# A change to a kernel

A Trainium2 kernel in raw Bass. Each change is traced through the code before it is run; then its result is given, and at the end why.

## The inputs

From the reference program:

~~~python
kernel_name = 'mk_decoder_preln_d1_seqx_r4_6c532a'
~~~

The reference program's inputs, by name, type and shape:

~~~text
x: float32 [16, 128, 512]
ctx_2048: float32 [16, 128, 512]
L0_attn_w_qkv: float32 [512, 1536]
L0_attn_w_proj: float32 [512, 512]
L0_xattn_w: float32 [512]
L0_xattn_u: float32 [512]
L0_ffn_Wg: float32 [8, 512]
L0_ffn_W1: float32 [8, 352, 512]
L0_ffn_W2: float32 [8, 352, 512]
L0_ffn_W3: float32 [8, 512, 352]
~~~

## The kernel

This version passes the check below. Parts that the changes do not touch are left out, as marked.

~~~python
from contextlib import ExitStack
import concourse.bass as bass
from concourse import mybir
F32 = mybir.dt.float32
F32R = mybir.dt.float32r
U32 = mybir.dt.uint32
I32 = mybir.dt.int32
ALU = mybir.AluOpType
ACT = mybir.ActivationFunctionType
AX_X = mybir.AxisListType.X
P = 128
D = 512
KD = D // P
H = 16
HD = D // H
HB = P // HD
NEG = -1e38
EPS = 1e-5
E = 8
FH = 352
KF = 3
W12 = KD * 2 * FH
WE = W12 + KF * D
NS = 40
WH = WE // 2
SCALE = float(HD) ** -0.5
CONSTS = [("ident", P), ("cos", HD), ("sin", HD), ("iota", P), ("tri", P), ("ones", P), ("mask", P),
          ("thr", 15), ("tok", 32), ("spare", 1)]
def wait_prev(eng, sem, n):
    if isinstance(n, int) and n <= 0:
        return
    eng.wait_ge(sem, n)
def decoder(nc, x, ctxT, w_qkv, w_proj, wkv_wu, wgT, w_moe, consts, x3_dram, out):
    B = x.shape[0] // P
    with ExitStack() as ctx:
        def sb(name, shape, dt=F32):
            return ctx.enter_context(nc.sbuf_tensor(name, shape, dt))
        def ps(name, shape):
            return ctx.enter_context(nc.psum_tensor(name, shape, F32))
        def sem(name):
            return ctx.enter_context(nc.semaphore(name))
        t0 = ps("t0", [P, D])
        vp = ps("vp", [P, D])
        qk_ps = ps("qk_ps", [P, 2, D])
        tp = ps("tp", [P, 2, D])
        so = ps("so", [P, 2, D])
        xres = sb("xres", [P, B, D])
        wbig = sb("wbig", [P, 4 * WE], F32R)
        q3 = KD * 3 * D
        wqkv_hi = wbig[:, 0:q3].rearrange("p (k n) -> p k n", k=KD)
        wqkv_lo = wbig[:, q3:2 * q3].rearrange("p (k n) -> p k n", k=KD)
        wproj_hi = wbig[:, 2 * q3:2 * q3 + KD * D].rearrange("p (k n) -> p k n", k=KD)
        wproj_lo = wbig[:, 2 * q3 + KD * D:2 * q3 + 2 * KD * D].rearrange("p (k n) -> p k n", k=KD)
        wexp = wbig[:].rearrange("p (b s n) -> p b s n", b=2, s=2)
        wraw = sb("wraw", [P, WE])
        cst = sb("cst", [P, consts.shape[1]])
        rot = wraw[:, 0:2 * D].rearrange("p (w n) -> p w n", w=2)
        qk = wraw[:, 2 * D:4 * D].rearrange("p (w n) -> p w n", w=2)
        at = {}
        off = 0
# ... lines 61 to 103 left out
        mv3 = sb("mv3", [P, 2])
        bst3 = sb("bst3", [P, 6])
        rstd3 = sb("rstd3", [P, 2])
        eps_c = sb("eps_c", [P, 1])
        hold = sb("hold", [P, 1])
        x3n = sb("x3n", [P, D])
        scratch = sb("scratch", [P, 4 * 2048])
        wqkv_raw = scratch[:, 0:KD * 3 * D].rearrange("p (k n) -> p k n", k=KD)
        wproj_raw = scratch[:, KD * 3 * D:].rearrange("p (k n) -> p k n", k=KD)
        prob = scratch[:, 0:2048].rearrange("p (h n) -> p h n", h=H)
        probT = scratch[:, 2048:4096].rearrange("p (h n) -> p h n", h=H)
        relu = scratch[:, 4096:6144].rearrange("p (s n) -> p s n", s=4)
        ez = scratch[:, 6144:8192].rearrange("p (s n) -> p s n", s=4)
        apq = relu[:, 0:2]
        x3T = relu[:, 2]
        hsb = qT[:].rearrange("p k n -> p (k n)")[:, 0:KF * P]
        gsb = kT[:, 0:FH]
        ea = kk
        names = """const_in w_tab_in wg_in stats1 mean1 lnv1 rstd1_ok xn_ok xnT_ps xhi xlo q_ps k_ps v_ps
        rope_a rope_b rope_c qk_ok ropeq_read ropek_read v_ok qT_ps kT_ps qT_ok kb_ok zero_ok s_ps
        mx_ok nb_ok exp_ok pt_ps pt_ok pv_ps rinv_ok o_ok oT_ps ohi olo proj_ps x1_ok st2 mv2_ok
        ln2 rs2 kn_ok knT_ps kT_ok vT_in ev_ok tab_ok om_ok kk_ok dm_ok rla rlb ea_ok ez_ok p_ok q_ok ap_ok
        nd_ok lnd rd_ok y_ok yT_ps x2_ok st3 mv3_ok ln3 rs3 x3_ok x3_out ones_ok wsplit_act wsplit_dve
        out_done wraw_in wlo_ok whi_ok x2_out spare_out x3T_ps x3T_ok sc_ps sc_ok top_ok oh_ok
        ds_ok e12_ok rk_ps sl_ok sel_ok inv_ps tab_set step m_idg m_xg m_xT m_xhi m_xlo m_gu m_silu m_h m_hT
        m_hhi m_hlo m_y m_yok m_sc held held_x held_y""".split()
        s = {n: sem(n) for n in names}
        x_in = [sem(f"x_in{g}") for g in range(4)]
        wq_in = [sem(f"wq_in{k}") for k in range(KD)]
        wp_in = sem("wp_in")
        groups = [(0, 1), (1, 4), (4, 10), (10, B)]
        block = ctx.enter_context(nc.Block())
        def schedule(eng, body):
            for i in range(5):
                body(i, True, i >= 1, i >= 2, i >= 3, i >= 4)
            with eng.Fori(5, B) as i:
                body(i, True, True, True, True, True)
            for i in range(B, B + 4):
                body(i, False, i < B + 1, i < B + 2, i < B + 3, True)
        def slots(eng, body):
            n = eng.value_load(nslot[0:1, 0:1], min_val=E - 3, max_val=NS - 4) + 3
            for k in range(3):
                body(k, True, k >= 1, k >= 2)
            with eng.Fori(3, n) as k:
                body(k, True, True, True)
            body(n, False, True, True)
            body(n + 1, False, False, True)
        def split_next(eng, k, rest):
            code = eng.value_load(tab[0:1, 1, bass.ds(k - 2, 1)], min_val=8, max_val=8 * E + 7)
            for half in range(2):
                with eng.If((code >> half) & 1 == 1):
                    other = (code >> 2) & 1
                    nxt = code >> 3
                    a = half * WH
                    hi = wexp[:, bass.ds(other, 1), 0, a:a + WH].rearrange("p o n -> p (o n)")
                    lo = wexp[:, bass.ds(other, 1), 1, a:a + WH].rearrange("p o n -> p (o n)")
                    if rest:
                        eng.wait_ge(s["whi_ok"], 2 * nxt + half + 1)
                        nc.vector.tensor_tensor(lo, wraw[:, a:a + WH], hi.bitcast(F32), ALU.subtract).then_inc(s["wlo_ok"], 1)
                    else:
                        if half == 0:
                            wait_prev(eng, s["m_y"], k - 2)
                            eng.wait_ge(s["wraw_in"], 16 * (nxt + 1))
                        nc.scalar.activation(hi, wraw[:, a:a + WH], ACT.Copy).then_inc(s["whi_ok"], 1)
        sel_p = wexp[:, 1].rearrange("p s n -> p (s n)")[:, 0:2 * B * P].rearrange("p (a n) -> p a n", n=P)
        sel_v = wexp[:, 1].rearrange("p s n -> p (s n)")[:, 2 * B * P:2 * B * (P + 3 * NS)].rearrange(
            "p (a v n) -> p a v n", v=3, n=NS)
        pos = [0]
        def tmp(*shape):
            n = 1
            for d in shape:
                n *= d
            a = scratch[:, pos[0]:pos[0] + n]
            pos[0] += n
            if len(shape) == 1:
                return a
            names = "abcd"[:len(shape)]
            return a.rearrange(f"p ({' '.join(names)}) -> p {' '.join(names)}", **dict(zip(names, shape)))
        top8, idx8 = tmp(B, 8), tmp(B, 8).bitcast(U32)
        ds12, e12 = tmp(B), tmp(B)
        idxf, oh = tmp(2, B), tmp(2, B, E)
        picked3 = tmp(B, E)
        picked = picked3.rearrange("p b e -> p (b e)")
        vals = tmp(2 * B, 3)
        @block.gpsimd
        def _(pool):
            def rotate(i, A, Bs, U, C, Ds):
                e = i - 4
                if Ds:
                    pool.wait_ge(s["rd_ok"], e + 1)
                    wait_prev(pool, s["yT_ps"], e)
                    nc.gpsimd.tensor_tensor(yT[:], apq[:, 0, :], rden[:], ALU.mult).then_inc(s["y_ok"], 1)
                if A:
                    for w, read in enumerate(("ropeq_read", "ropek_read")):
                        pool.wait_ge(s["rope_a"], 2 * i + w + 1)
                        pool.wait_ge(s[read], 2 * i + 2)
                        nc.gpsimd.tensor_tensor(qk[:, w, :], qk[:, w, :], rot[:, w, :], ALU.add).then_inc(s["qk_ok"], 1)
            schedule(pool, rotate)
            pool.wait_ge(s["x3_out"], 16 * B)
            pool.wait_ge(s["x2_out"], 16 * B)
            pool.wait_ge(s["spare_out"], 32)
            pool.wait_ge(s["tab_set"], 1)
            nc.gpsimd.memset(holdp[:], 0.0).then_inc(s["held"], 1)
            pool.wait_ge(s["held"], 1)
            def gather():
                nc.gpsimd.indirect_dma_start(xn[:], None, x3_dram, bass.IndirectOffsetOnAxis(ap=idg[:], axis=0)).then_inc(s["m_xg"], 16)
            pool.wait_ge(s["m_idg"], 1)
            gather()
            def carry(c, sem):
                nc.gpsimd.tensor_tensor(holdp[:, c:c + 1], holdp[:, 2:3], holdp[:, 2:3], ALU.add).then_inc(sem, 1)
            def moe(k, X, M1, M2):
                if X:
                    wait_prev(pool, s["held_x"], k)
                    pool.wait_ge(s["m_idg"], k + 2)
                    carry(0, s["held_x"])
                    gather()
                if M2:
                    wait_prev(pool, s["held_y"], k - 2)
                    pool.wait_ge(s["m_yok"], k - 1)
                    carry(1, s["held_y"])
                    nc.gpsimd.indirect_dma_start(out, bass.IndirectOffsetOnAxis(ap=ids_out[:], axis=0), o_sb[:], None,
                                                 compute_op=ALU.add).then_inc(s["m_sc"], 16)
            slots(pool, moe)
            n = pool.value_load(nslot[0:1, 0:1], min_val=E - 3, max_val=NS - 4) + 3
            pool.wait_ge(s["m_sc"], 16 * n)
            pool.wait_ge(s["m_xg"], 16 * (n + 1))
        @block.sync
        def _(sp):
            sp.dma_start(cst[:], consts).then_inc(s["const_in"], 16)
            xv = x.rearrange("(b t) d -> t b d", t=P)
            sp.dma_start(xres[:, 0:1, :], xv[:, 0:1, :]).then_inc(x_in[0], 16)
            for k in range(KD):
                sp.dma_start(wqkv_raw[:, k, :], w_qkv[k * P:(k + 1) * P, :]).then_inc(wq_in[k], 16)
            sp.dma_start(wproj_raw, w_proj.rearrange("(k p) n -> p k n", p=P)).then_inc(wp_in, 16)
            sp.dma_start(wg_sb[:], wgT).then_inc(s["wg_in"], 16)
            sp.dma_start(wu_in[:], wkv_wu).then_inc(s["w_tab_in"], 16)
            for g, (a, b) in enumerate(groups[1:]):
                sp.dma_start(xres[:, a:b, :], xv[:, a:b, :]).then_inc(x_in[g + 1], 16)
            sp.wait_ge(s["zero_ok"], 1)
            sp.dma_start(x3_dram[B * P:B * P + P, :], o_sb[:]).then_inc(s["spare_out"], 16)
            sp.dma_start(out[B * P:B * P + P, :], o_sb[:]).then_inc(s["spare_out"], 16)
            def body(i, A, Bs, U, C, Ds):
                if C:
                    c = i - 3
                    wait_prev(sp, s["ev_ok"], c)
                    sp.dma_start(vT[:].rearrange("p (k t) -> p k t", k=KD), ctxT[bass.ds(c, 1)].rearrange("o p k t -> p (o k) t")).then_inc(s["vT_in"], 16)
                if Ds:
                    e = i - 4
                    sp.wait_ge(s["x2_ok"], e + 1)
                    sp.dma_start(out[bass.ds(e * P, P), :], xres[:, bass.ds(e, 1), :].rearrange("p o n -> p (o n)")).then_inc(s["x2_out"], 16)
                    sp.wait_ge(s["x3_ok"], e + 1)
                    sp.dma_start(x3_dram[bass.ds(e * P, P), :], x3n[:]).then_inc(s["x3_out"], 16)
            schedule(sp, body)
            sp.wait_ge(s["kT_ps"], B)
            for e in range(E):
                wait_prev(sp, s["wlo_ok"], 2 * e)
                sp.dma_start(wraw[:], w_moe[e]).then_inc(s["wraw_in"], 16)
            sp.wait_ge(s["x2_out"], 16 * B)
            sp.wait_ge(s["x3_out"], 16 * B)
        @block.tensor
        def _(pe):
            def three(dst, k, hi, lo, w_hi, w_lo, first, last):
                pe.matmul(dst, hi[:, k, :], w_hi, start=first, stop=False)
                pe.matmul(dst, hi[:, k, :], w_lo, start=False, stop=False)
                return pe.matmul(dst, lo[:, k, :], w_hi, start=False, stop=last)
            def turn(dst, src):
                for k in range(KD):
                    mm = pe.transpose(dst[:, k * P:(k + 1) * P], src[:, k * P:(k + 1) * P], idm)
                return mm
            def project(dst, hi, lo, w_hi, w_lo, a):
                for k in range(KD):
                    mm = three(dst, k, hi, lo, w_hi[:, k, a:a + D], w_lo[:, k, a:a + D], k == 0, k == KD - 1)
                return mm
            pe.wait_ge(s["const_in"], 16)
            def body(i, A, Bs, U, C, Ds):
                t, u, c, e = i - 1, i - 2, i - 3, i - 4
                def score(j):
                    pe.matmul(so[:, j % 2, :], qT[:, j, :], kblk[:, j].rearrange("p r n -> p (r n)"),
                              start=True, stop=True).then_inc(s["s_ps"], 1)
                def turn_prob(j):
                    pe.wait_ge(s["exp_ok"], 4 * t + j + 1)
                    for r in range(HB):
                        mm = pe.transpose(tp[:, j % 2, r * P:(r + 1) * P], prob[:, HB * j + r, :], idm)
                    mm.then_inc(s["pt_ps"], 1)
                def pv(j):
                    for r in range(HB):
                        h = HB * j + r
                        a = (h % 8) * (HD + 1)
                        mm = pe.matmul(so[:, h // 8, a:a + HD + 1], probT[:, h, :], vext[:, h, :], start=True, stop=True)
                    mm.then_inc(s["pv_ps"], 1)
                if C:
                    pe.wait_ge(s["kn_ok"], c + 1)
                    if isinstance(i, int) and i <= 4:
                        pe.wait_ge(s["xlo"], i)
                    else:
                        pe.wait_ge(s["sc_ok"], e)
                    turn(t0[:], kn).then_inc(s["knT_ps"], 1)
                if Bs:
# ... lines 302 to 305 left out
                if Bs:
                    if isinstance(i, int) and i <= 2:
                        wait_prev(pe, s["v_ok"], t)
                    else:
                        pe.wait_ge(s["x1_ok"], i - 2)
                    project(vp[:], xnT_hi, xnT_lo, wqkv_hi, wqkv_lo, 2 * D).then_inc(s["v_ps"], 1)
                if A:
                    pe.wait_ge(s["xn_ok"], i + 1)
                    if C:
                        pe.wait_ge(s["kT_ok"], c + 1)
                    else:
                        wait_prev(pe, s["xlo"], i)
                    turn(t0[:], xn).then_inc(s["xnT_ps"], 1)
# ... lines 319 to 324 left out
                if U:
                    pe.wait_ge(s["o_ok"], 2 * u + 2)
                    if Bs:
                        pe.wait_ge(s["v_ok"], t + 1)
                    else:
                        pe.wait_ge(s["x1_ok"], u)
                    turn(vp[:], o_sb).then_inc(s["oT_ps"], 1)
                if A:
                    if isinstance(i, int) and i == 0:
                        pe.wait_ge(s["wsplit_dve"], KD)
                        pe.wait_ge(s["wsplit_act"], KD)
# ... lines 336 to 346 left out
                if Ds:
# ... lines 348 to 350 left out
                    elif C:
                        pe.wait_ge(s["kT_ok"], c + 1)
                    else:
                        pe.wait_ge(s["sc_ok"], e)
                    turn(t0[:], yT).then_inc(s["yT_ps"], 1)
                if U:
                    if isinstance(i, int) and i == 2:
                        pe.wait_ge(s["wsplit_dve"], KD + 1)
                        pe.wait_ge(s["wsplit_act"], KD + 1)
# ... lines 360 to 364 left out
                for k in range(KD):
                    if A:
                        mm = three(qk_ps[:, 1, :], k, xnT_hi, xnT_lo, wqkv_hi[:, k, D:2 * D], wqkv_lo[:, k, D:2 * D],
                                   k == 0, k == KD - 1)
                        if k == KD - 1:
                            mm.then_inc(s["k_ps"], 1)
                    if Bs and k < 2:
                        if k == 0:
                            pe.wait_ge(s["exp_ok"], 4 * t + 3)
# ... lines 374 to 380 left out
                if Ds:
                    pe.wait_ge(s["x3_ok"], e + 1)
                    turn(t0[:], x3n).then_inc(s["x3T_ps"], 1)
                if Bs:
                    pe.wait_ge(s["pt_ok"], 4 * t + 3)
                    pv(2)
                if Ds:
                    if isinstance(i, int) and i == 4:
                        pe.wait_ge(s["wg_in"], 16)
                    pe.wait_ge(s["x3T_ok"], e + 1)
                    for k in range(KD):
                        mm = pe.matmul(t0[:, 0:E], x3T[:, k * P:(k + 1) * P], wg_sb[:, k, :], start=k == 0, stop=k == KD - 1)
                    mm.then_inc(s["sc_ps"], 1)
                if Bs:
                    pe.wait_ge(s["pt_ok"], 4 * t + 4)
                    pv(3)
            schedule(pe, body)
            pe.wait_ge(s["oh_ok"], 3)
            pe.matmul(t0[:, 0:P], at["tri"], picked, start=True, stop=True)
            pe.matmul(t0[:, P:2 * P], at["ones"], picked, start=True, stop=True).then_inc(s["rk_ps"], 1)
            pe.wait_ge(s["sel_ok"], 2)
            for a in range(2 * B):
                mm = pe.matmul(vp[:, 0:3 * NS], sel_p[:, a, :], sel_v[:, a].rearrange("p v n -> p (v n)"),
                               start=a == 0, stop=a == 2 * B - 1)
            mm.then_inc(s["inv_ps"], 1)
            pe.wait_ge(s["tab_set"], 1)
            def moe(k, X, M1, M2):
                if M1 or M2:
                    code = pe.value_load(tab[0:1, 0, bass.ds(k - 1, 1)], min_val=2, max_val=2 * E + 3)
                    par2 = code & 1
                    need = code >> 1
                    par1 = (need + 1) & 1
                if M2:
                    pe.wait_ge(s["m_h"], k - 1)
                    wait_prev(pe, s["m_hlo"], k - 2)
                    for f in range(KF):
                        n = min(P, FH - f * P)
                        mm = pe.transpose(vp[0:n, f * P:(f + 1) * P], hsb[:, f * P:f * P + n], idm)
                    mm.then_inc(s["m_hT"], 1)
                if X:
                    pe.wait_ge(s["m_xg"], 16 * (k + 1))
                    wait_prev(pe, s["m_xlo"], k)
                    turn(t0[:], xn).then_inc(s["m_xT"], 1)
                if M1:
                    pe.wait_ge(s["wlo_ok"], 2 * need)
                    pe.wait_ge(s["m_xlo"], k)
                    wait_prev(pe, s["m_h"], k - 1)
                    for g in range(2):
                        for f in range(KD):
                            a = f * 2 * FH + g * FH
                            w_hi = wexp[:, bass.ds(par1, 1), 0, a:a + FH].rearrange("p o n -> p (o n)")
                            w_lo = wexp[:, bass.ds(par1, 1), 1, a:a + FH].rearrange("p o n -> p (o n)")
                            mm = three(qk_ps[:, g, 0:FH], f, xnT_hi, xnT_lo, w_hi, w_lo, f == 0, f == KD - 1)
                    mm.then_inc(s["m_gu"], 1)
                if M2:
                    pe.wait_ge(s["m_hlo"], k - 1)
                    wait_prev(pe, s["m_yok"], k - 2)
                    for f in range(KF):
                        n = min(P, FH - f * P)
                        a = W12 + f * D
                        w_hi = wexp[0:n, bass.ds(par2, 1), 0, a:a + D].rearrange("p o n -> p (o n)")
                        w_lo = wexp[0:n, bass.ds(par2, 1), 1, a:a + D].rearrange("p o n -> p (o n)")
                        mm = three(tp[:, 0, :], f, oT_hi[0:n], oT_lo[0:n], w_hi, w_lo, f == 0, f == KF - 1)
                    mm.then_inc(s["m_y"], 1)
            slots(pe, moe)
        @block.scalar
        def _(act):
            nc.scalar.preload_act_table_set("natural_log_exp_and_others")
            for k in range(KD):
                act.wait_ge(wq_in[k], 16)
                nc.scalar.activation(wqkv_hi[:, k, :], wqkv_raw[:, k, :], ACT.Copy).then_inc(s["wsplit_act"], 1)
            act.wait_ge(wp_in, 16)
            nc.scalar.activation(wproj_hi, wproj_raw, ACT.Copy).then_inc(s["wsplit_act"], 1)
            for g, (a, b) in enumerate(groups):
                act.wait_ge(s["mean1"], b)
# ... lines 456 to 458 left out
            def body(i, A, Bs, U, C, Ds):
                t, u, c, e = i - 1, i - 2, i - 3, i - 4
                def exps(j):
                    act.wait_ge(s["nb_ok"], 4 * t + j + 1)
                    wait_prev(act, s["pt_ps"], 4 * t + j - 3 if not isinstance(t, int) or t > 0 else 0)
                    for r in range(HB):
                        h = HB * j + r
                        a = nc.scalar.activation(prob[:, h, :], so[:, j % 2, r * P:(r + 1) * P], ACT.Exp,
                                                 bias=nb[:, h:h + 1], scale=SCALE)
                    a.then_inc(s["exp_ok"], 1)
                def take_prob(j):
                    act.wait_ge(s["pt_ps"], 4 * t + j + 1)
                    wait_prev(act, s["pv_ps"], 4 * t if not isinstance(t, int) or t > 0 else 0)
                    nc.scalar.activation(probT[:, HB * j:HB * j + HB, :].rearrange("p h n -> p (h n)"),
                                         tp[:, j % 2, :], ACT.Copy).then_inc(s["pt_ok"], 1)
                if C:
                    act.wait_ge(s["knT_ps"], c + 1)
                    wait_prev(act, s["kk_ok"], c)
                    nc.scalar.activation(kT[:], t0[:], ACT.Copy).then_inc(s["kT_ok"], 1)
                if Bs:
                    act.wait_ge(s["kT_ps"], t + 1)
                    if isinstance(i, int) and i == 1:
                        act.wait_ge(s["zero_ok"], 1)
                    for r in range(HB):
                        nc.scalar.activation(kblk[HD * r:HD * r + HD, :, r, :],
                                             tp[HD * r:HD * r + HD, 1, :].rearrange("p (k n) -> p k n", k=KD),
                                             ACT.Copy).then_inc(s["kb_ok"], 1)
                if Bs:
                    act.wait_ge(s["v_ps"], t + 1)
                    wait_prev(act, s["pv_ps"], 4 * t)
                    nc.scalar.activation(vext[:, :, 0:HD], vp[:].rearrange("p (h d) -> p h d", h=H),
                                         ACT.Copy).then_inc(s["v_ok"], 1)
                if A:
                    act.wait_ge(s["xnT_ps"], i + 1)
                    wait_prev(act, s["v_ps"], i)
                    nc.scalar.activation(xnT_hi[:].rearrange("p k n -> p (k n)"), t0[:], ACT.Copy).then_inc(s["xhi"], 1)
                if C:
                    act.wait_ge(s["dm_ok"], c + 1)
# ... lines 497 to 502 left out
                if U:
                    act.wait_ge(s["oT_ps"], u + 1)
                    wait_prev(act, s["proj_ps"], u)
                    nc.scalar.activation(oT_hi[:].rearrange("p k n -> p (k n)"), vp[:], ACT.Copy).then_inc(s["ohi"], 1)
                if C:
                    wait_prev(act, s["sc_ps"], c - 1)
                    nc.scalar.activation(relu[:, 2:4, :], kk[:], ACT.Relu).then_inc(s["rlb"], 1)
                if Bs:
# ... lines 511 to 531 left out
                    act.wait_ge(s["mv2_ok"], u + 1)
                    nc.scalar.activation(rstd2[:, 0:1], mv2[:, 1:2], ACT.Ln, bias=eps_c[:, 0:1]).then_inc(s["ln2"], 1)
                    act.wait_ge(s["ln2"], u + 1)
                    nc.scalar.activation(rstd2[:, 1:2], rstd2[:, 0:1], ACT.Exp, scale=-0.5).then_inc(s["rs2"], 1)
                if Bs:
                    take_prob(2)
                if Bs:
                    take_prob(3)
                if Ds:
                    act.wait_ge(s["x3T_ps"], e + 1)
                    wait_prev(act, s["sc_ps"], e)
                    if C:
                        act.wait_ge(s["ez_ok"], c + 1)
                    nc.scalar.activation(x3T, t0[:], ACT.Copy).then_inc(s["x3T_ok"], 1)
                if C:
                    act.wait_ge(s["nd_ok"], c + 1)
                    wait_prev(act, s["y_ok"], c)
                    nc.scalar.activation(rden[:], apq[:, 1, :], ACT.Ln).then_inc(s["lnd"], 1)
                    act.wait_ge(s["lnd"], c + 1)
                    nc.scalar.activation(rden[:], rden[:], ACT.Exp, scale=-1.0).then_inc(s["rd_ok"], 1)
            schedule(act, body)
            act.wait_ge(s["ds_ok"], 1)
            nc.scalar.activation(e12, ds12, ACT.Exp).then_inc(s["e12_ok"], 1)
            act.wait_ge(s["wraw_in"], 16)
            nc.scalar.activation(wexp[:, 0, 0, :], wraw[:], ACT.Copy).then_inc(s["whi_ok"], 2)
            act.wait_ge(s["tab_set"], 1)
            def moe(k, X, M1, M2):
                if M2:
                    act.wait_ge(s["m_hT"], k - 1)
                    wait_prev(act, s["m_y"], k - 2)
                    nc.scalar.activation(oT_hi[:, 0:KF, :].rearrange("p k n -> p (k n)"), vp[:, 0:KF * P],
                                         ACT.Copy).then_inc(s["m_hhi"], 1)
                    split_next(act, k, False)
                if M1:
                    act.wait_ge(s["m_gu"], k)
                    wait_prev(act, s["m_h"], k - 1)
                    nc.scalar.activation(gsb, qk_ps[:, 0, 0:FH], ACT.Silu).then_inc(s["m_silu"], 1)
                if X:
                    act.wait_ge(s["m_xT"], k + 1)
                    wait_prev(act, s["m_gu"], k)
                    nc.scalar.activation(xnT_hi[:].rearrange("p k n -> p (k n)"), t0[:], ACT.Copy).then_inc(s["m_xhi"], 1)
            slots(act, moe)
        @block.vector
        def _(dve):
            v = nc.vector
            v.memset(eps_c[:], EPS)
            for tile in (kblk, omax, pq, o_sb):
                v.memset(tile[:], 0.0)
            v.memset(vext[:, :, HD:HD + 1], 1.0).then_inc(s["zero_ok"], 1)
            dve.wait_ge(s["zero_ok"], 1)
            for g, (lo, hi) in enumerate(groups):
                dve.wait_ge(x_in[g], 16)
                for b in range(lo, hi):
                    v.bn_stats(bst[:, b, :], xres[:, b, :]).then_inc(s["stats1"], 1)
                    dve.wait_ge(s["stats1"], b + 1)
                    v.bn_aggr(mv1[:, b, :], bst[:, b, :]).then_inc(s["mean1"], 1)
                if g == 0:
                    for k in range(KD):
                        dve.wait_ge(s["wsplit_act"], k + 1)
                        v.tensor_tensor(wqkv_lo[:, k, :], wqkv_raw[:, k, :], wqkv_hi[:, k, :].bitcast(F32),
                                        ALU.subtract).then_inc(s["wsplit_dve"], 1)
                    dve.wait_ge(s["wsplit_act"], KD + 1)
                    v.tensor_tensor(wproj_lo, wproj_raw, wproj_hi.bitcast(F32),
                                    ALU.subtract).then_inc(s["wsplit_dve"], 1)
            dve.wait_ge(s["w_tab_in"], 16)
            v.tensor_copy(wtab[:, 0], wu_in[:, 0, :].rearrange("p (k o) -> p k o", o=1).broadcast_to([P, KD, P])).then_inc(s["tab_ok"], 1)
# ... lines 598 to 603 left out
            def normalise(dst, src, mean, rstd):
                return v.tensor_scalar(dst, src, mean, rstd, ALU.subtract, ALU.mult)
            def body(i, A, Bs, U, C, Ds):
                t, u, c, e = i - 1, i - 2, i - 3, i - 4
                def maxes(j):
                    dve.wait_ge(s["s_ps"], 4 * t + j + 1)
                    v.tensor_reduce(mx[:, HB * j:HB * j + HB], so[:, j % 2, :].rearrange("p (r n) -> p r n", r=HB),
                                    AX_X, ALU.max).then_inc(s["mx_ok"], 1)
                    dve.wait_ge(s["mx_ok"], 4 * t + j + 1)
                    v.tensor_scalar(nb[:, HB * j:HB * j + HB], mx[:, HB * j:HB * j + HB], -SCALE, None,
                                    ALU.mult).then_inc(s["nb_ok"], 1)
                def rope(w, ready, read):
                    dve.wait_ge(s[ready], i + 1)
                    wait_prev(dve, s["qk_ok"], 2 * i)
                    src = qk_ps[:, w, :].rearrange("p (h d) -> p h d", h=H)
                    cosb = cos_sb.rearrange("p (o d) -> p o d", o=1).broadcast_to([P, H, HD])
                    v.tensor_tensor(rot[:, w, :].rearrange("p (h d) -> p h d", h=H), src, cosb,
                                    ALU.mult).then_inc(s["rope_a"], 1)
                    s4 = qk_ps[:, w, :].rearrange("p (h d two) -> p h d two", h=H, two=2)
                    d4 = qk[:, w, :].rearrange("p (h d two) -> p h d two", h=H, two=2)
                    for a in range(2):
                        sn = sin_sb.rearrange("p (o d two) -> p o d two", o=1, two=2)[:, :, :, a].broadcast_to([P, H, HD // 2])
                        v.tensor_tensor(d4[:, :, :, a], s4[:, :, :, 1 - a], sn, ALU.mult).then_inc(s[read], 1)
                if A:
# ... lines 628 to 631 left out
                    wait_prev(dve, s["xnT_ps"], i)
                    normalise(xn[:], xres[:, bass.ds(i, 1), :].rearrange("p o n -> p (o n)"), mv1[:, bass.ds(i, 1), 0], rstd1[:, bass.ds(i, 1)]).then_inc(s["xn_ok"], 1)
                if Bs:
                    dve.wait_ge(s["qT_ps"], t + 1)
                    v.tensor_copy(qT[:].rearrange("p k n -> p (k n)"), tp[:, 0, :]).then_inc(s["qT_ok"], 1)
                if C:
                    dve.wait_ge(s["kT_ok"], c + 1)
                    v.tensor_tensor_scan(omax[:, 1:], wtab[:, 0].rearrange("p k n -> p (k n)"), kT[:], 0.0, ALU.add, ALU.max).then_inc(s["om_ok"], 1)
                    v.tensor_tensor(kk[:], kT[:].rearrange("p (o n) -> p o n", o=1).broadcast_to([P, 2, D]),
                                    wtab[:].rearrange("p a k n -> p a (k n)"), ALU.subtract).then_inc(s["kk_ok"], 1)
                    dve.wait_ge(s["om_ok"], c + 1)
                    dve.wait_ge(s["kk_ok"], c + 1)
                    v.tensor_tensor(kk[:], omax[:, 0:D].rearrange("p (o n) -> p o n", o=1).broadcast_to([P, 2, D]),
                                    kk[:], ALU.subtract).then_inc(s["dm_ok"], 1)
                if A:
                    dve.wait_ge(s["xhi"], i + 1)
                    v.tensor_tensor(xnT_lo[:].rearrange("p k n -> p (k n)"), t0[:],
                                    xnT_hi[:].rearrange("p k n -> p (k n)").bitcast(F32), ALU.subtract).then_inc(s["xlo"], 1)
                if Bs:
                    maxes(0)
# ... lines 652 to 654 left out
                if U:
                    dve.wait_ge(s["ohi"], u + 1)
                    v.tensor_tensor(oT_lo[:].rearrange("p k n -> p (k n)"), vp[:],
                                    oT_hi[:].rearrange("p k n -> p (k n)").bitcast(F32), ALU.subtract).then_inc(s["olo"], 1)
                if Bs:
                    maxes(2)
                    maxes(3)
                if Ds:
                    xr = xres[:, bass.ds(e, 1), :].rearrange("p o n -> p (o n)")
                    dve.wait_ge(s["yT_ps"], e + 1)
                    v.tensor_tensor(xr, xr, t0[:], ALU.add).then_inc(s["x2_ok"], 1)
# ... lines 666 to 677 left out
                if U:
                    xu = xres[:, bass.ds(u, 1), :].rearrange("p o n -> p (o n)")
                    dve.wait_ge(s["proj_ps"], u + 1)
                    v.tensor_tensor(xu, xu, vp[:], ALU.add).then_inc(s["x1_ok"], 1)
# ... lines 682 to 710 left out
                if Ds:
                    dve.wait_ge(s["sc_ps"], e + 1)
                    v.tensor_scalar(sc_all[:, bass.ds(e, 1), :].rearrange("p o n -> p (o n)"), t0[:, 0:E], 0.0, None,
                                    ALU.add).then_inc(s["sc_ok"], 1)
                if Bs:
                    for half in range(2):
                        dve.wait_ge(s["pv_ps"], 4 * t + 2 * half + 2)
                        ov = so[:, half, 0:8 * (HD + 1)].rearrange("p (h d) -> p h d", h=8)
                        v.reciprocal(rinv[:, 8 * half:8 * half + 8], ov[:, :, HD]).then_inc(s["rinv_ok"], 1)
                        dve.wait_ge(s["rinv_ok"], 2 * t + half + 1)
                        wait_prev(dve, s["oT_ps"], t)
                        if isinstance(i, int) and i == 1:
                            dve.wait_ge(s["spare_out"], 32)
                        v.tensor_tensor(o_sb[:, half * D // 2:(half + 1) * D // 2].rearrange("p (h d) -> p h d", h=8),
                                        ov[:, :, 0:HD],
                                        rinv[:, 8 * half:8 * half + 8].rearrange("p (h o) -> p h o", o=1).broadcast_to([P, 8, HD]),
                                        ALU.mult).then_inc(s["o_ok"], 1)
            schedule(dve, body)
            nstep = [0]
            def then(ins):
                nstep[0] += 1
                ins.then_inc(s["step"], 1)
                dve.wait_ge(s["step"], nstep[0])
            dve.wait_ge(s["sc_ok"], B)
            for b in range(B):
                v.max(top8[:, b, :], sc_all[:, b, :]).then_inc(s["top_ok"], 1)
            for b in range(B):
                dve.wait_ge(s["top_ok"], b + 1)
                v.max_index(idx8[:, b, :], top8[:, b, :], sc_all[:, b, :]).then_inc(s["step"], 1)
            nstep[0] += B
            dve.wait_ge(s["top_ok"], B)
            v.tensor_tensor(ds12, top8[:, :, 1], top8[:, :, 0], ALU.subtract).then_inc(s["ds_ok"], 1)
            dve.wait_ge(s["step"], nstep[0])
            then(v.tensor_copy(idxf, idx8[:, :, 0:2].rearrange("p b k -> p k b")))
            expert = at["iota"][:, 0:E].rearrange("p (o e) -> p o e", o=1)
            dve.wait_ge(s["const_in"], 16)
            for a in range(2):
                v.tensor_tensor(oh[:, a], expert.broadcast_to([P, B, E]),
                                idxf[:, a].rearrange("p (b o) -> p b o", o=1).broadcast_to([P, B, E]), ALU.is_equal).then_inc(s["oh_ok"], 1)
            dve.wait_ge(s["oh_ok"], 2)
            v.tensor_tensor(picked3, oh[:, 0], oh[:, 1], ALU.add).then_inc(s["oh_ok"], 1)
            dve.wait_ge(s["e12_ok"], 1)
            den, pk = tmp(B), tmp(2, B)
# ... lines 754 to 760 left out
            v.tensor_copy(vals[:, :, 1], phi[:].bitcast(F32))
            then(v.tensor_tensor(vals[:, :, 2], pkf, phi[:].bitcast(F32), ALU.subtract))
            dve.wait_ge(s["rk_ps"], 1)
            tot, cum, cmp, cnt, last, first = tmp(E, B), tmp(E, B), tmp(E, B - 1), tmp(E), tmp(E), tmp(E)
# ... lines 765 to 771 left out
            then(v.tensor_tensor_scan(last, at["ones"][:, 0:E], cnt, 0.0, ALU.mult, ALU.add))
            then(v.tensor_tensor(first, last, cnt, ALU.subtract))
            then(v.tensor_tensor(cum, cum, tot, ALU.subtract))
            then(v.tensor_scalar(first, first, float(P), None, ALU.mult))
            then(v.tensor_tensor(cum, cum, first.rearrange("p (e o) -> p e o", o=1).broadcast_to([P, E, B]), ALU.add))
# ... lines 777 to 798 left out
            then(v.tensor_tensor(sc, at["iota"][:, 0:NS].rearrange("p (n o) -> p n o", o=1).broadcast_to([P, NS, E]),
                                 last.rearrange("p (o e) -> p o e", o=1).broadcast_to([P, NS, E]), ALU.is_ge))
            then(v.tensor_reduce(es, sc, AX_X, ALU.add))
            v.memset(prev[:, 0:1], 1.0)
            v.memset(prev[:, NS:NS + 1], 1.0)
            then(v.tensor_tensor(prev[:, 1:NS], es[:, 1:NS], es[:, 0:NS - 1], ALU.subtract))
            half2, more, odd, own = tmp(NS), tmp(NS), tmp(NS), tmp(NS)
            v.tensor_copy(tab[:, 0, :], es)
            v.memset(half2[:, 0:1], 0.0)
            then(v.tensor_tensor(half2[:, 1:NS], prev[:, 0:NS - 1], prev[:, 1:NS], ALU.is_gt))
            then(v.tensor_tensor(more, prev[:, 0:NS], prev[:, 1:NS + 1], ALU.mult))
            then(v.tensor_tensor(half2, half2, more, ALU.add))
            then(v.scalar_tensor_tensor(out=half2, in0=half2, scalar=2.0, in1=prev[:, 0:NS], op0=ALU.mult, op1=ALU.add))
            then(v.scalar_tensor_tensor(out=half2, in0=es, scalar=E - 1.0, in1=half2, op0=ALU.is_lt, op1=ALU.mult))
            then(v.tensor_scalar(tab[:, 1, :], tab[:, 0, :], 1, None, ALU.bitwise_and))
            then(v.tensor_copy(odd, tab[:, 1, :]))
            then(v.scalar_tensor_tensor(out=own, in0=es, scalar=8.0, in1=half2, op0=ALU.mult, op1=ALU.add))
            then(v.tensor_scalar(own, own, 12.0, None, ALU.add))
            then(v.scalar_tensor_tensor(out=tab[:, 1, :], in0=odd, scalar=-4.0, in1=own, op0=ALU.mult, op1=ALU.add))
            v.tensor_scalar(tab[:, 0, 0:1], es[:, 0:1], 2.0, 2.0, ALU.mult, ALU.add)
            then(v.tensor_scalar(own, es, 2.0, 2.0, ALU.mult, ALU.add))
            then(v.tensor_tensor(tab[:, 0, 1:NS], odd[:, 0:NS - 1], own[:, 1:NS], ALU.add))
            v.tensor_scalar(nslot[:, 0:1], last[:, E - 1:E], -3.0, None, ALU.add)
            dve.wait_ge(s["whi_ok"], 2)
            v.tensor_tensor(wexp[:, 0, 1, :], wraw[:], wexp[:, 0, 0, :].bitcast(F32), ALU.subtract).then_inc(s["wlo_ok"], 2)
            dve.wait_ge(s["inv_ps"], 1)
            inv, pad = tmp(3, NS), tmp(NS)
            then(v.tensor_copy(inv, vp[:, 0:3 * NS].rearrange("p (v n) -> p v n", v=3)))
            v.tensor_tensor(w_sb[:], inv[:, 1], inv[:, 2], ALU.add)
            then(v.tensor_scalar(pad, inv[:, 0], 0.0, at["spare"], ALU.is_equal, ALU.mult))
            then(v.scalar_tensor_tensor(out=ids_sb[:], in0=inv[:, 0], scalar=-1.0, in1=pad, op0=ALU.add, op1=ALU.add))
            v.tensor_copy(idg[:], ids_sb[:, 0:1]).then_inc(s["m_idg"], 1)
            v.memset(hold[:], 0.0).then_inc(s["tab_set"], 1)
            dve.wait_ge(s["tab_set"], 1)
            def moe(k, X, M1, M2):
                if X:
                    dve.wait_ge(s["m_xT"], k + 1)
                    v.tensor_scalar(idg[:], ids_sb[:, bass.ds(k + 1, 1)], 0.0, None, ALU.add).then_inc(s["m_idg"], 1)
                if M2:
                    dve.wait_ge(s["m_hhi"], k - 1)
                    v.tensor_tensor(oT_lo[:, 0:KF, :].rearrange("p k n -> p (k n)"), vp[:, 0:KF * P],
                                    oT_hi[:, 0:KF, :].rearrange("p k n -> p (k n)").bitcast(F32), ALU.subtract).then_inc(s["m_hlo"], 1)
                    split_next(dve, k, True)
                if M1:
                    dve.wait_ge(s["m_silu"], k)
                    wait_prev(dve, s["m_hT"], k - 1)
                    v.tensor_tensor(hsb[:, 0:FH], qk_ps[:, 1, 0:FH], gsb, ALU.mult).then_inc(s["m_h"], 1)
                if X:
                    dve.wait_ge(s["m_xhi"], k + 1)
                    v.tensor_tensor(xnT_lo[:].rearrange("p k n -> p (k n)"), t0[:],
                                    xnT_hi[:].rearrange("p k n -> p (k n)").bitcast(F32), ALU.subtract).then_inc(s["m_xlo"], 1)
                if M2:
                    dve.wait_ge(s["m_y"], k - 1)
                    wait_prev(dve, s["m_sc"], 16 * (k - 2))
                    v.tensor_scalar(ids_out[:], ids_sb[:, bass.ds(k - 2, 1)], 0.0, None, ALU.add)
                    v.tensor_scalar(o_sb[:], tp[:, 0, :], w_sb[:, bass.ds(k - 2, 1)], None, ALU.mult).then_inc(s["m_yok"], 1)
            slots(dve, moe)
def kernel(**inputs):
    import numpy as np
    import concourse.bacc as bacc
    from concourse.bass_utils import run_bass_kernel_spmd
    f32 = np.float32
    T, DM, HW = 128, 512, 32
    a = {n: np.ascontiguousarray(v) for n, v in inputs.items()}
    NB = a["x"].shape[0]
# ... lines 864 to 867 left out
    NE, FF, KB = a["L0_ffn_W1"].shape[0], a["L0_ffn_W1"].shape[1], DM // 128
# ... lines 869 to 878 left out
    consts = {
        "ident": np.eye(128), "cos": np.repeat(np.cos(angle), 2, axis=-1), "sin": sin, "iota": col(row),
        "tri": np.triu(np.ones((128, 128)), 1), "ones": np.ones((128, 128)),
        "mask": col(np.tile(np.arange(NB) > 0, NE)), "thr": col(128 * np.arange(1, NB)),
        "tok": row[:, None] + 1 + 128 * np.tile(np.arange(NB), 2)[None, :], "spare": NB * T + 1 + row[:, None],
    }
    arrays = {
# ... lines 886 to 889 left out
        "wgT": np.ascontiguousarray(a["L0_ffn_Wg"].reshape(NE, KB, 128).transpose(2, 1, 0)),
        "w_moe": moe,
        "consts": np.concatenate([consts[n].astype(f32) for n, _ in CONSTS], axis=1),
    }
    nc = bacc.Bacc("TRN2", target_bir_lowering=False, num_devices=1)
    args = [nc.dram_tensor(n, v.shape, mybir.dt.from_np(v.dtype), kind="ExternalInput").ap() for n, v in arrays.items()]
    x3 = nc.dram_tensor("x3n_rows", (NB * T + 128, DM), F32).ap()
    out = nc.dram_tensor("y_out", (NB * T + 128, DM), F32, kind="ExternalOutput").ap()
# ... lines 898 to 901 left out
~~~

## The check

Each version is built for the chip and then run in the instruction-level simulator with its race detector on. The run must end, and the outputs must be finite and agree with the reference within bounds. A version can fail by a data race, a semaphore race, a deadlock, NaN or inf, wrong values, a read of memory that it has not written, or a refusal by the build. The simulator fills memory that was never written with NaN and refuses most reads of bytes that still belong to an earlier tile.

## Change 1, to the kernel above

~~~diff
--- before.py
+++ after.py
@@ -22,7 +22,7 @@
 W12 = KD * 2 * FH
 WE = W12 + KF * D
 NS = 40
-WH = WE // 2
+WQ = WE // 4
 SCALE = float(HD) ** -0.5
 CONSTS = [("ident", P), ("cos", HD), ("sin", HD), ("iota", P), ("tri", P), ("ones", P), ("mask", P),
           ("thr", 15), ("tok", 32), ("spare", 1)]
@@ -124,13 +124,14 @@
         mx_ok nb_ok exp_ok pt_ps pt_ok pv_ps rinv_ok o_ok oT_ps ohi olo proj_ps x1_ok st2 mv2_ok
         ln2 rs2 kn_ok knT_ps kT_ok vT_in ev_ok tab_ok om_ok kk_ok dm_ok rla rlb ea_ok ez_ok p_ok q_ok ap_ok
         nd_ok lnd rd_ok y_ok yT_ps x2_ok st3 mv3_ok ln3 rs3 x3_ok x3_out ones_ok wsplit_act wsplit_dve
-        out_done wraw_in wlo_ok whi_ok x2_out spare_out x3T_ps x3T_ok sc_ps sc_ok top_ok oh_ok
+        out_done wlo_ok whi_ok x2_out spare_out x3T_ps x3T_ok sc_ps sc_ok top_ok oh_ok
         ds_ok e12_ok rk_ps sl_ok sel_ok inv_ps tab_set step m_idg m_xg m_xT m_xhi m_xlo m_gu m_silu m_h m_hT
         m_hhi m_hlo m_y m_yok m_sc held held_x held_y""".split()
         s = {n: sem(n) for n in names}
         x_in = [sem(f"x_in{g}") for g in range(4)]
         wq_in = [sem(f"wq_in{k}") for k in range(KD)]
         wp_in = sem("wp_in")
+        wraw_in = [sem("wraw_in0"), sem("wraw_in1")]
         groups = [(0, 1), (1, 4), (4, 10), (10, B)]
         block = ctx.enter_context(nc.Block())
         def schedule(eng, body):
@@ -154,17 +155,19 @@
                 with eng.If((code >> half) & 1 == 1):
                     other = (code >> 2) & 1
                     nxt = code >> 3
-                    a = half * WH
-                    hi = wexp[:, bass.ds(other, 1), 0, a:a + WH].rearrange("p o n -> p (o n)")
-                    lo = wexp[:, bass.ds(other, 1), 1, a:a + WH].rearrange("p o n -> p (o n)")
-                    if rest:
-                        eng.wait_ge(s["whi_ok"], 2 * nxt + half + 1)
-                        nc.vector.tensor_tensor(lo, wraw[:, a:a + WH], hi.bitcast(F32), ALU.subtract).then_inc(s["wlo_ok"], 1)
-                    else:
-                        if half == 0:
-                            wait_prev(eng, s["m_y"], k - 2)
-                            eng.wait_ge(s["wraw_in"], 16 * (nxt + 1))
-                        nc.scalar.activation(hi, wraw[:, a:a + WH], ACT.Copy).then_inc(s["whi_ok"], 1)
+                    if not rest and half == 0:
+                        wait_prev(eng, s["m_y"], k - 2)
+                    if not rest:
+                        eng.wait_ge(wraw_in[half], 16 * nxt + 16)
+                    for q in (2 * half, 2 * half + 1):
+                        a = q * WQ
+                        hi = wexp[:, bass.ds(other, 1), 0, a:a + WQ].rearrange("p o n -> p (o n)")
+                        lo = wexp[:, bass.ds(other, 1), 1, a:a + WQ].rearrange("p o n -> p (o n)")
+                        if rest:
+                            eng.wait_ge(s["whi_ok"], 4 * nxt + q + 1)
+                            nc.vector.tensor_tensor(lo, wraw[:, a:a + WQ], hi.bitcast(F32), ALU.subtract).then_inc(s["wlo_ok"], 1)
+                        else:
+                            nc.scalar.activation(hi, wraw[:, a:a + WQ], ACT.Copy).then_inc(s["whi_ok"], 1)
         sel_p = wexp[:, 1].rearrange("p s n -> p (s n)")[:, 0:2 * B * P].rearrange("p (a n) -> p a n", n=P)
         sel_v = wexp[:, 1].rearrange("p s n -> p (s n)")[:, 2 * B * P:2 * B * (P + 3 * NS)].rearrange(
             "p (a v n) -> p a v n", v=3, n=NS)
@@ -215,6 +218,7 @@
                 if X:
                     wait_prev(pool, s["held_x"], k)
                     pool.wait_ge(s["m_idg"], k + 2)
+                    pool.wait_ge(s["m_xT"], k + 1)
                     carry(0, s["held_x"])
                     gather()
                 if M2:
@@ -256,8 +260,11 @@
             schedule(sp, body)
             sp.wait_ge(s["kT_ps"], B)
             for e in range(E):
-                wait_prev(sp, s["wlo_ok"], 2 * e)
-                sp.dma_start(wraw[:], w_moe[e]).then_inc(s["wraw_in"], 16)
+                for half in range(2):
+                    if e > 0:
+                        sp.wait_ge(s["wlo_ok"], 4 * (e - 1) + 2 * half + 2)
+                    a = 2 * half * WQ
+                    sp.dma_start(wraw[:, a:a + 2 * WQ], w_moe[e][:, a:a + 2 * WQ]).then_inc(wraw_in[half], 16)
             sp.wait_ge(s["x2_out"], 16 * B)
             sp.wait_ge(s["x3_out"], 16 * B)
         @block.tensor
@@ -422,7 +429,7 @@
                     wait_prev(pe, s["m_xlo"], k)
                     turn(t0[:], xn).then_inc(s["m_xT"], 1)
                 if M1:
-                    pe.wait_ge(s["wlo_ok"], 2 * need)
+                    pe.wait_ge(s["wlo_ok"], 4 * need)
                     pe.wait_ge(s["m_xlo"], k)
                     wait_prev(pe, s["m_h"], k - 1)
                     for g in range(2):
@@ -552,8 +559,9 @@
             schedule(act, body)
             act.wait_ge(s["ds_ok"], 1)
             nc.scalar.activation(e12, ds12, ACT.Exp).then_inc(s["e12_ok"], 1)
-            act.wait_ge(s["wraw_in"], 16)
-            nc.scalar.activation(wexp[:, 0, 0, :], wraw[:], ACT.Copy).then_inc(s["whi_ok"], 2)
+            act.wait_ge(wraw_in[0], 16)
+            act.wait_ge(wraw_in[1], 16)
+            nc.scalar.activation(wexp[:, 0, 0, :], wraw[:], ACT.Copy).then_inc(s["whi_ok"], 4)
             act.wait_ge(s["tab_set"], 1)
             def moe(k, X, M1, M2):
                 if M2:
@@ -819,8 +827,8 @@
             then(v.tensor_scalar(own, es, 2.0, 2.0, ALU.mult, ALU.add))
             then(v.tensor_tensor(tab[:, 0, 1:NS], odd[:, 0:NS - 1], own[:, 1:NS], ALU.add))
             v.tensor_scalar(nslot[:, 0:1], last[:, E - 1:E], -3.0, None, ALU.add)
-            dve.wait_ge(s["whi_ok"], 2)
-            v.tensor_tensor(wexp[:, 0, 1, :], wraw[:], wexp[:, 0, 0, :].bitcast(F32), ALU.subtract).then_inc(s["wlo_ok"], 2)
+            dve.wait_ge(s["whi_ok"], 4)
+            v.tensor_tensor(wexp[:, 0, 1, :], wraw[:], wexp[:, 0, 0, :].bitcast(F32), ALU.subtract).then_inc(s["wlo_ok"], 4)
             dve.wait_ge(s["inv_ps"], 1)
             inv, pad = tmp(3, NS), tmp(NS)
             then(v.tensor_copy(inv, vp[:, 0:3 * NS].rearrange("p (v n) -> p v n", v=3)))
@@ -832,7 +840,7 @@
             dve.wait_ge(s["tab_set"], 1)
             def moe(k, X, M1, M2):
                 if X:
-                    dve.wait_ge(s["m_xT"], k + 1)
+                    dve.wait_ge(s["m_xg"], 16 * (k + 1))
                     v.tensor_scalar(idg[:], ids_sb[:, bass.ds(k + 1, 1)], 0.0, None, ALU.add).then_inc(s["m_idg"], 1)
                 if M2:
                     dve.wait_ge(s["m_hhi"], k - 1)
~~~

### Trace

1. The diff, hunk by hunk.
 - Constants: `WH = WE // 2` becomes `WQ = WE // 4`.
 - Semaphores: `wraw_in` leaves the name list, and a list of two semaphores replaces it.
 - `split_next`: each half is done as two quarters, `whi_ok`/`wlo_ok` count 4 per expert, and `wraw_in[half]` is awaited.
 - Pool `moe`: adds `pool.wait_ge(s["m_xT"], k + 1)`.
 - SP: two half DMAs into `wraw` per expert, with new `wlo_ok` thresholds.
 - PE `M1`: `2 * need` becomes `4 * need`.
 - ACT: expert 0 waits on both halves and increments `whi_ok` by 4.
 - DVE: expert 0 waits for 4 and increments `wlo_ok` by 4.
 - DVE `moe`: the `idg` write waits on `m_xg` 16(k+1) in place of `m_xT` k+1.

2. Sizes. W12 = 4·2·352 = 2816, KF·D = 1536 and WE = 4352. WQ = 1088 and 4·1088 = 4352, so nothing is left over. Quarters start at 0, 1088, 2176 and 3264. DMA halves are [0,2176) and [2176,4352), exactly quarters {0,1} and {2,3}. No SBUF is added. One more semaphore on roughly 120 stays under the 256 on the core, of which some are reserved. The printed uses of `s["wraw_in"]` are all replaced, and `WH` has no printed use left.

3. Does the table still decode? `own` = 8·es + half2 + 12, less 4·odd, which is 8(es+1) + 4(1−odd) + half2. So `nxt` = es+1, `other` is the opposite parity, and the low bits choose the halves. Bit 0 is set on an expert's first slot. Bit 1 is set on its second slot, or on the first when it is the only one. `tab[:, 0]` gives `need` = es+1. The encoding does not depend on the counting unit, so only the thresholds had to change.

4. Do the `whi_ok`/`wlo_ok` counts agree? Expert 0 brings both to 4. For nxt=1, ACT increments to 5, 6, 7, 8. DVE waits `4 * nxt + q + 1` = 5, 6, 7, 8, then raises `wlo_ok` likewise. For nxt=7 the range is 29 to 32. PE for expert 0 waits 4·1 = 4, for expert 1 waits 8, and for expert 7 waits 32. Each semaphore has one incrementing engine. Both halves of an expert land before its PE wait is met.

5. Can SP overwrite a half of `wraw` still being read? The wait is `4 * (e - 1) + 2 * half + 2`.
 - e=1: 2 and 4. Expert 0's single increment takes 0 to 4 only after its whole subtraction, so both are safe.
 - e=2: 6 and 8. Value 6 means DVE finished quarters 0 and 1 of expert 1, and 8 means quarters 2 and 3.
 - e=7: 26 and 28, where expert 6 occupies 25 to 28.
 ACT's reads of those quarters precede DVE's through `whi_ok`. ACT may read half 1 while DMA writes half 0, on disjoint columns. The WAR question closes on these thresholds.

6. Can DMA completions be mixed up? Two half DMAs can be in flight at once, and the Trainium skill (DMA: Bandwidth & Descriptors) warns that two in-flight DMAs sharing one semaphore can meet a wait early and that HWDGE completion is not FIFO. Here each half has its own semaphore. On `wraw_in[0]`, DMA e+1 is issued only after `wlo_ok` ≥ 4e+2, which follows ACT's wait for 16(e+1). So one DMA per semaphore is outstanding. Expert 0's ACT copy waits on both semaphores before reading all of `wraw`.

7. Is the first `wraw` load ordered against `rot` and `qk`, which live in columns 0 to 2047? Both e=0 halves come after `sp.wait_ge(s["kT_ps"], B)`, where the single DMA stood, and the `if e > 0` guard only skips the wait that `wait_prev` skipped at 0. The left-out lines for `kT_ps` are not touched. The start point and total range are the same, so nothing printed becomes newly exposed.

8. Is the target buffer in `wexp` free? At step k the split belongs to slot k−2. Bit 0 is that expert's first slot, so the other parity was last read by slot k−3. `wait_prev(eng, s["m_y"], k - 2)` covers slots 0 to k−3. It is still taken before quarter 0, and bit 1 never precedes bit 0 for an expert. DVE's `lo` writes follow through `whi_ok`.

9. Does splitting create a cycle for a single-slot expert? At step k PE does the hT transpose, then X, then M1 waiting 4·need. ACT does `m_hhi`, then all four quarters, needing both DMAs of nxt. Those need `wlo_ok` up to 4·nxt, produced at an earlier step. SP's queue order nxt half 0, nxt half 1, nxt+1 half 0 never puts a needed load behind one that waits for it. DVE does `m_hlo`, then its quarters. Nothing there waits on the blocked M1.

10. The gather path: can gather k+1 overwrite `xn` while PE transposes slot k? Formerly `m_idg` carried that order through DVE's `m_xT` wait. DVE no longer gives it, but Pool now waits `m_xT` ≥ k+1 itself before `gather()`. k=0: PE waits `m_xg` 16, transposes, sets `m_xT`=1, and Pool then issues gather 1. k=n−1: Pool waits `m_xT` n, which PE's last X supplies.

11. Can DVE rewrite `idg` while gather k still reads it? DVE waits `m_xg` ≥ 16(k+1), gather k's full count. Could a partial count of gather k+1 help meet it? Gather k+1 needs `m_idg` ≥ k+2, which comes only from the write after this wait. PE's equal wait is protected by Pool's `m_xT` wait. The first rewrite at k=0 follows the initial `tensor_copy` through `m_idg` 1, gather 0, `m_xg` 16. Only one gather is outstanding at a time.

12. Did DVE's lost `m_xT` wait protect anything else? `oT_lo` is covered by `m_hhi`, behind which ACT waited `m_y` k−2. `hsb` has `m_hT` k−1. `t0` and `xnT_lo` have `m_xhi`, itself after `m_xT` k+1 and `m_gu` k. `vp` on ACT and DVE is sequenced by `m_hhi`, so there is no shared-bank access. `o_sb` and `ids_out` have `m_sc`. None relied on the removed wait.

13. Could Pool stall? At step k it waits `m_xT` k+1, and PE's X of step k needs gather k and `m_h` k−1. DVE's step k−1 needs `m_sc` 16(k−3), whose scatter Pool issued by step k−2. The chain only goes backwards. Carry and gather keep their queue order, and column 0 of `holdp` keeps its `held_x` wait.

14. Legality. `w_moe[e][:, a:a+2176]` into matching columns is a plain fp32 HWDGE copy with 128 partitions, rows contiguous. The quarter operands stay on ACT and DVE in SBUF with the same dtypes. Increments of 4 extend the passing increments of 2. The Trainium skill does not say how large a compute increment may be, which leaves a small build risk, along with a few more register expressions.

15. Weighing. No fault was found. The riskiest new access is gather k+1 writing `xn`, closed by `pool.wait_ge(s["m_xT"], k + 1)`. Next is the half overwrite of `wraw`, closed by `4 * (e - 1) + 2 * half + 2`. The forecast is a pass.

Verdict before the run: it passes the check (chance of passing: 91 in 100).

### Result

The version passed the check.

## Why change 1 passed

A near version failed with a semaphore race:

~~~text
SemaphoreRace: Activation (I-2752) waits for semaphore $176 wraw_in >= 48, which can be met by SP (I-316) (incremented it to 48) and also by SP (I-318) (incremented it to 64): on hardware the wait may pass after either.
~~~

From that version to this one:

~~~diff
--- before.py
+++ after.py
@@ -125,5 +125,5 @@
         ln2 rs2 kn_ok knT_ps kT_ok vT_in ev_ok tab_ok om_ok kk_ok dm_ok rla rlb ea_ok ez_ok p_ok q_ok ap_ok
         nd_ok lnd rd_ok y_ok yT_ps x2_ok st3 mv3_ok ln3 rs3 x3_ok x3_out ones_ok wsplit_act wsplit_dve
-        out_done wraw_in wlo_ok whi_ok x2_out spare_out x3T_ps x3T_ok sc_ps sc_ok top_ok oh_ok
+        out_done wlo_ok whi_ok x2_out spare_out x3T_ps x3T_ok sc_ps sc_ok top_ok oh_ok
         ds_ok e12_ok rk_ps sl_ok sel_ok inv_ps tab_set step m_idg m_xg m_xT m_xhi m_xlo m_gu m_silu m_h m_hT
         m_hhi m_hlo m_y m_yok m_sc held held_x held_y""".split()
@@ -132,4 +132,5 @@
         wq_in = [sem(f"wq_in{k}") for k in range(KD)]
         wp_in = sem("wp_in")
+        wraw_in = [sem("wraw_in0"), sem("wraw_in1")]
         groups = [(0, 1), (1, 4), (4, 10), (10, B)]
         block = ctx.enter_context(nc.Block())
@@ -158,5 +159,5 @@
                         wait_prev(eng, s["m_y"], k - 2)
                     if not rest:
-                        eng.wait_ge(s["wraw_in"], 32 * nxt + 16 * half + 16)
+                        eng.wait_ge(wraw_in[half], 16 * nxt + 16)
                     for q in (2 * half, 2 * half + 1):
                         a = q * WQ
@@ -264,5 +265,5 @@
                         sp.wait_ge(s["wlo_ok"], 4 * (e - 1) + 2 * half + 2)
                     a = 2 * half * WQ
-                    sp.dma_start(wraw[:, a:a + 2 * WQ], w_moe[e][:, a:a + 2 * WQ]).then_inc(s["wraw_in"], 16)
+                    sp.dma_start(wraw[:, a:a + 2 * WQ], w_moe[e][:, a:a + 2 * WQ]).then_inc(wraw_in[half], 16)
             sp.wait_ge(s["x2_out"], 16 * B)
             sp.wait_ge(s["x3_out"], 16 * B)
@@ -559,5 +560,6 @@
             act.wait_ge(s["ds_ok"], 1)
             nc.scalar.activation(e12, ds12, ACT.Exp).then_inc(s["e12_ok"], 1)
-            act.wait_ge(s["wraw_in"], 32)
+            act.wait_ge(wraw_in[0], 16)
+            act.wait_ge(wraw_in[1], 16)
             nc.scalar.activation(wexp[:, 0, 0, :], wraw[:], ACT.Copy).then_inc(s["whi_ok"], 4)
             act.wait_ge(s["tab_set"], 1)
~~~

The riskiest place is the counting of the two half loads of `wraw`. Expert 0 raises `wlo_ok` from 0 to 4 in one increment. SP's waits for expert 1 are `4 * (e - 1) + 2 * half + 2` = 2 and 4, so both loads can be in flight together.

In the near version both incremented one `wraw_in`. ACT's wait for expert 1, half 0 was 32 + 0 + 16 = 48. The message names exactly this: SP (I-316) took it to 48 and SP (I-318) to 64, and the wait may pass after either. The Trainium skill (DMA: Bandwidth & Descriptors) gives the reason: HWDGE completions are not FIFO, and two in-flight DMAs sharing a semaphore can fill each other's count.

Here `then_inc(wraw_in[half], 16)` and `eng.wait_ge(wraw_in[half], 16 * nxt + 16)` give each half its own count. The next load of half 0 waits for `wlo_ok` 4e+2, and that of half 1 for 4e+4. DVE reaches these values only after ACT has passed its wait on that half, so each semaphore has one load outstanding. Expert 0's whole-row copy waits on both.

The moved `idg` wait also holds. Pool's `pool.wait_ge(s["m_xT"], k + 1)` protects `xn`, and DVE's `m_xg` wait precedes the `m_idg` increment that lets the next gather go.

The trace in hindsight. The forecast was right. Step 6 decided it: it names two half loads in flight, the shared-semaphore danger, and one outstanding DMA per semaphore. The near version's message confirms that danger at `wraw_in >= 48`. Step 5's thresholds for expert 1 (2 and 4) recount correctly, as do steps 4, 10 and 11. One sentence of step 14 is false: it says that the skill gives no size for a compute increment, but the skill's list of key constraints puts compute semaphores at 1. Step 7 leans partly on left-out lines around `kT_ps`, which the diff leaves alone. The pass settles step 14's doubt for this build: an increment of 4 on a compute instruction and the added register expressions were accepted. Nothing here was run on a chip.

To carry over. When one DMA is split into pieces that may be in flight together, check that each piece awaited separately has its own semaphore and that its next load is issued only after the consumer's wait on the previous one has passed, or after the previous load has completed.
